# A change to a kernel

A Trainium2 kernel in raw Bass. Each change is traced through the code before it is run; then its result is given, and at the end why.

## The inputs

The reference program's inputs, by name, type and shape:

~~~text
x: float32 [6250, 32]
src: int32 [106250]
dst: int32 [106250]
edge_attr_3: float32 [106250, 3]
L0_gnn_g: float32 [32, 192]
L0_gnn_mu: float32 [6, 3]
L0_gnn_sigma: float32 [6, 3]
L0_gnn_root: float32 [32, 32]
L0_gnn_bias: float32 [32]
L1_gnn_W1_l: float32 [32, 64]
L1_gnn_b1: float32 [64]
L1_gnn_W1_r: float32 [32, 64]
L1_gnn_W2_l: float32 [64, 32]
L1_gnn_b2: float32 [32]
L1_gnn_W2_r: float32 [64, 32]
L2_gnn_stn1_w: float32 [125, 1, 64]
L2_gnn_stn1_b: float32 [64]
L2_gnn_stn2_w: float32 [125, 64, 64]
L2_gnn_stn2_b: float32 [64]
L2_gnn_stn3_w: float32 [64, 64]
L2_gnn_stn3_b: float32 [64]
L2_gnn_stn4_w: float32 [64, 3]
L2_gnn_stn4_b: float32 [3]
L2_gnn_conv_w: float32 [125, 32, 32]
L2_gnn_conv_b: float32 [32]
L3_gnn_W_l_in: float32 [64, 32]
L3_gnn_b_l_in: float32 [64]
L3_gnn_W_r_in: float32 [64, 32]
L3_gnn_W_l_out: float32 [32, 64]
L3_gnn_b_l_out: float32 [32]
L3_gnn_W_r_out: float32 [32, 64]
~~~

## The kernel

This version passes the check below. Parts that the changes do not touch are left out, as marked.

~~~python
from contextlib import ExitStack
import numpy as np
import concourse.bass as bass
from concourse import mybir
F32 = mybir.dt.float32
I32 = mybir.dt.int32
I16 = mybir.dt.int16
BF16 = mybir.dt.bfloat16
F16 = mybir.dt.float16
ALU = mybir.AluOpType
ACT = mybir.ActivationFunctionType
AX = mybir.AxisListType
ENG = mybir.EngineType
ds = bass.ds
P = 128
N = 6250
E = 106250
C = 32
NB = -(-N // P)
NP = NB * P
EP, EJ = P, 832
# ... lines 22 to 28 left out
G = 4
R = 4
STEP = G * R
TILES_N = -(-((E + NB * (P - 1)) // P) // STEP) * STEP
# ... lines 33 to 35 left out
RUN = 8
PAYW = RUN // 2 + 1
QUADS = P // RUN
TILES_D = -(-((E + (RUN - 1) * NB * NB + NB * (P - RUN)) // P + 1) // STEP) * STEP
UBD = 6
NTD = -(-((E + (RUN - 1) * NB * NB + NB * (P - RUN)) // P + 1) // (UBD * G))
assert NTD * UBD * G <= TILES_D
DSETS = TILES_D * QUADS // P
SSETS = -(-(((E + (RUN - 1) * NB * NB) // RUN + NB * (P - 1)) // P + 1) // 16) * 16
RUNW = 112
assert NT * TURN == TILES_N and NT % 2 == 0
CELLS = 64
TILES_C = -(-((E + CELLS * (P - 1)) // P) // STEP) * STEP
TD = TILES_D + STEP
TC = TILES_C + G
AW = C + 1
PER_BANK = 512 // AW
ABANKS = -(-NB // PER_BANK)
PER_BANK2 = 512 // (2 * AW)
ABANKS2 = -(-NB // PER_BANK2)
MQ = 8
MAPLEN = MQ * P
assert max(TILES_C, TILES_N, TILES_D, SSETS) <= MAPLEN
KS, KD = 5, 3
KW = KS ** KD
KG = 6
XW = KG * C
FAR = float(1 << 20)
RLOC, RSRC, RDLOC, RATT, RFRAC, RROWR, RROWC, RBLK, RW = 0, 1, 2, 3, 6, 9, 10, 11, 12
MSRC, MLOC, MATT, MGAU, MFRAC, MROWR, MROWC, META = 0, 1, 2, 5, 11, 14, 15, 16
DREC = XW + META
SRC, LOC, ATT, NEWP, FRAC, ROWR, ROWC, DW = 0, 1, 2, 5, 8, 11, 12, 13
# ... lines 68 to 71 left out
def build(nc, A, out, debug=None):
    ctx = ExitStack()
    with ctx:
        uniq = [0]
        def sb_in(c, name, shape, dt=F32):
            uniq[0] += 1
            return c.enter_context(nc.sbuf_tensor(f"{name}_{uniq[0]}", shape, dt))
        phase_sems = []
        def sem_in(c, name):
            uniq[0] += 1
            phase_sems.append(nc.alloc_semaphore(f"{name}_{uniq[0]}"))
            return phase_sems[-1]
# ... lines 84 to 87 left out
        def dram(name, shape, dt=F32):
            return nc.dram_tensor(name, shape, dt).ap()
# ... lines 90 to 96 stand in the diff
        src_d = dram("src_d", (P * TILES_D,))
        run_ids = dram("run_ids", (P * SSETS, PAYW))
        loc_s = dram("loc_s", (SSETS * RUN * P,), BF16)
        F1, F2 = 64, 32
        cell1 = dram("cell1", (P * TC, F1 + 4))
# ... lines 102 to 104 left out
        iota_f = sb_in(ctx, "iota_f", [P, P])
        ident = sb_in(ctx, "ident", [P, P])
        ident_b = sb_in(ctx, "ident_b", [P, P], BF16)
        before = sb_in(ctx, "before", [P, P])
        ones = sb_in(ctx, "ones", [P, P])
        lane_c = sb_in(ctx, "lane_c", [P, 1])
# ... lines 111 to 114 left out
        maps = {k: sb_in(ctx, f"maps_{k}", [1, tiles], I32) for k, tiles in (
# ... lines 116 to 119 left out
        tick = nc.alloc_semaphore("tick")
        def bcast(ap, shape):
            return ap.to_broadcast(shape)
        def sort_bases(then, c, totals):
            tot_i, nt, st, endt = c["tot_i"], c["nt"], c["st"], c["endt"]
            bins = totals.shape[-1]
            then(nc.vector.tensor_scalar(tot_i[:, :], totals, float(P - 1), None, ALU.add))
            then(nc.vector.tensor_scalar(tot_i[:, :], tot_i[:, :], 7, None, ALU.arith_shift_right))
            then(nc.vector.tensor_copy(nt[:, :], tot_i[:, :]))
# ... lines 129 to 134 stand in the diff
            then(nc.vector.tensor_tensor(cmp[:, :, B], bcast(endt[:, B].unsqueeze(1), [P, MQ, bins]),
                                         bcast(tau[:, :].unsqueeze(2), [P, MQ, bins]), ALU.is_le))
            then(nc.vector.tensor_reduce(tb[:, :], cmp[:, :, B], AX.X, ALU.add))
            then(nc.vector.tensor_scalar(tb[:, :], tb[:, :], float(bins - 1), None, ALU.min))
            if tag[0] == "c":
                then(nc.vector.tensor_copy(tbi[:, :], tb[:, :]))
                then(nc.vector.tensor_scalar(c["d0"][:, :], tbi[:, :], 4, None, ALU.arith_shift_right))
                then(nc.vector.tensor_scalar(c["d1"][:, :], tbi[:, :], 2, None, ALU.arith_shift_right))
# ... lines 143 to 160 stand in the diff
        def count_bins(v, c, key, bins):
            marks = c["marks"]
            for b in range(bins):
                if b >= 2:
                    v.wait_ge(c["counted"], b - 1)
                nc.vector.tensor_scalar(marks[b % 2][:, :], key, iota_f[:, b:b + 1], None, ALU.is_equal).then_inc(c["marked"], 1)
            nc.vector.memset(c["rank"][:, :], NOWHERE).then_inc(c["kept"], 1)
# ... lines 168 to 178 left out
        def keep_ranks(v, then, c, key, bins, tiles, row_out):
            marks, rank, pos, lane, half = c["marks"], c["rank"], c["pos"], c["lane"], c["rank"].shape[1] // 2
            def keep(b):
                v.wait_ge(c["ranked"], b + 1)
                v.wait_ge(c["kept"], b + 1)
# ... lines 184 to 226 left out
        def rank_pe(pe, c, bins):
            marks, half = c["marks"], c["rank"].shape[1] // 2
            pe.wait_ge(c["carried"], 1)
            for b in range(bins):
                pe.wait_ge(c["marked"], bins + b + 1)
                if b >= 2:
                    pe.wait_ge(c["kept"], b)
                for h in range(2):
                    at = ps[:, 4 + 2 * (b % 2) + h, 0:half]
# ... lines 236 to 239 left out
        def sort_pe(pe, c, bins):
            count_pe(pe, c, bins)
            pe.wait_ge(c["spread"], 1)
# ... lines 243 to 256 stand in the diff
            s["marks"] = [sb_in(c, f"mark{n}", [P, cols], BF16) for n in range(2)]
            s["parts"] = sb_in(c, "parts", [P, cols], F16)
# ... lines 259 to 270 left out
        def sort_consts(then, s):
# ... lines 272 to 276 left out
            then(nc.vector.tensor_tensor(s["twice"][:, :], ident[:, 0:CELLS], ident[:, CELLS:P], ALU.add))
            then(nc.vector.scalar_tensor_tensor(out=place[:, :], in0=ident[:, 0:CELLS], scalar=float(P), in1=ident[:, CELLS:P],
# ... lines 279 to 285 stand in the diff
        def cells_dve(then, pseudo, i0, frac, key):
            then(nc.vector.tensor_scalar(frac, pseudo, float(KS - 1), None, ALU.mult))
            then(nc.vector.tensor_scalar(i0, frac, 1.0, None, ALU.is_ge))
            then(nc.vector.scalar_tensor_tensor(out=i0, in0=frac, scalar=2.0, in1=i0, op0=ALU.is_ge, op1=ALU.add))
            then(nc.vector.scalar_tensor_tensor(out=i0, in0=frac, scalar=3.0, in1=i0, op0=ALU.is_ge, op1=ALU.add))
# ... lines 291 to 296 left out
        def chain(v, sem):
            at = [0]
            def then(ins):
                at[0] += 1
                ins.then_inc(sem, 1)
                v.wait_ge(sem, at[0])
# ... lines 303 to 332 left out
        def blank_tables(eng, sem, tables):
            parts, filled = 8, 0
            for table, pad, tiles in tables:
                groups = tiles // 2
                view = table.rearrange("(p t u) w -> p t (u w)", p=P, u=2)
# ... lines 338 to 351 left out
        with ExitStack() as c:
            src_i = sb_in(c, "src_i", [EP, EJ], I32)
            dst_i = sb_in(c, "dst_i", [EP, EJ], I32)
            att = sb_in(c, "att", [EP, EJ, 3])
            key = sb_in(c, "key", [EP, EJ])
# ... lines 357 to 409 left out
                def _(pool):
                    nc.gpsimd.iota(iota_i[:, :], [[1, P]], 0, 0).then_inc(s_io, 1)
                    nc.gpsimd.iota(lane_i[:, :], [[0, 1]], 0, 1).then_inc(s_io, 1)
                    nc.gpsimd.iota(tau_i[:, :], [[1, MQ]], 0, MQ).then_inc(s_io, 1)
                @block.tensor
                def _(pe):
                    sort_pe(pe, srt["r"], 50)
                    sort_pe(pe, srt["c1"], CELLS)
# ... lines 418 to 484 left out
                def _(act):
                    scatter_feed(act, rings, rec_n[:, :, RROWR], rec_n[:, :, :], 0, True)
                    act.wait_ge(s_var, 1)
                    nc.scalar.activation(std[:, :], var[:, :], ACT.Sqrt).then_inc(s_std, 1)
                    with act.Fori(1, NTURN) as i:
                        scatter_feed(act, rings, rec_n[:, :, RROWR], rec_n[:, :, :], i, False)
                @block.gpsimd
                def _(pool):
                    scatter_pool(pool, rings, rec_r, P * TILES_N)
# ... lines 494 to 560 left out
        NI, NID = TILES_N // STEP, TILES_D // STEP
# ... lines 562 to 568 left out
        def one_hot(oh, rec, t, word):
            return hot_of(oh, rec[:, ds(t, G), word])
        def block_ids(eng, key, t, top, count=G):
            _, ids = nc.values_load_multi_w_load_instructions(
                maps[key][0:1, ds(t, count)], engines=[eng], min_val=0, max_val=top,
                skip_runtime_bounds_check_because="the map's entries are bounded where it is made")
            return ids
        def place_by_runs(row_d):
            COLS = TILES_N
# ... lines 578 to 596 left out
                    def _(sp):
                        sp.dma_start(rec_s[:, :, :].rearrange("p t w -> p (t w)"), rec_r.rearrange("(p t) w -> p (t w)", p=P)).then_inc(s_ld, 16)
                        sp.dma_start(tb_i[:, :], map_dram["r"].rearrange("(p q) -> p q", q=MQ)).then_inc(s_ld, 16)
                        sp.dma_start(map_i[:, :], bcast(map_dram["r"].unsqueeze(0), [CELLS, MAPLEN])).then_inc(s_ld, 16)
                        sort_sp(sp, w, "d", "d")
                        sort_sp(sp, w2, "s", "s")
                        sp.wait_ge(s_ld, 48)
# ... lines 604 to 684 left out
        def split_planes(then, to, rows, rest, t=None):
# ... lines 686 to 700 left out
        def layer_norm(hT, kept=None, planes=None):
# ... lines 702 to 758 left out
                    def _(sp):
                        sp.wait_ge(s_h, 1)
# ... lines 761 to 777 left out
        def send_runs(planes):
            W = RUNW
            RING = 4
            UNROLL = 16
            HU = UNROLL // 2
# ... lines 783 to 787 left out
            with ExitStack() as c:
                loc, hot = sb_in(c, "loc", [P, 2, HU, RUN * P], BF16), sb_in(c, "hot", [P, RING, RUN * P], BF16)
# ... lines 790 to 792 left out
                s_hot, s_pick, s_fill, s_idx = (sem_in(c, n) for n in ("hot", "picked", "filled", "indexed"))
                with nc.Block() as block:
# ... lines 795 to 829 left out
                    def _(act):
                        def body(i, first):
                            for m in range(UNROLL):
                                k, u = i * UNROLL + m, m // HU
                                if m % HU == 0:
                                    if not first:
                                        act.wait_ge(sent[u], 16 * HU * i)
                                    nc.scalar.copy(idx[:, u, :], to_run[:, ds(i * UNROLL + m, HU)]).then_inc(s_idx, 1)
                                act.wait_ge(s_pick, k + 1 + RING)
                                nc.scalar.copy(rec[:, m, :].bitcast(BF16).rearrange("p (h w) -> p h w", h=2),
                                               ps[:, 2 * (m % RING):2 * (m % RING) + 2, 0:HR * W]).then_inc(s_fill, 1)
                        turns(act, TURNS, body)
                    @block.gpsimd
                    def _(pool):
                        last_row = nc.gpsimd.to_reg(DSETS * P - 1)
                        with pool.Fori(0, TURNS) as i:
                            for m in range(UNROLL):
                                u = m // HU
                                if m % HU == 0:
                                    pool.wait_ge(s_idx, 2 * i + u + 1)
                                    nc.gpsimd.sem_inc(tick, 1)
                                if m % 2 == 0:
                                    pool.wait_ge(s_fill, i * UNROLL + m + 2 + RING)
                                    nc.gpsimd.sem_inc(tick, 1)
# ... lines 854 to 856 left out
                                    bounds_check=last_row, oob_is_err=False).then_inc(sent[u], 16)
                        for u in range(2):
# ... lines 859 to 993 stand in the diff
                for b in range(DSETS):
# ... lines 995 to 999 left out
        def source_runs(pay, idx):
# ... lines 1001 to 1004 left out
            with ExitStack() as c:
# ... lines 1006 to 1008 left out
                loc, none = sb_in(c, "loc", [P, DSETS, RUN]), sb_in(c, "none", [P, DSETS, RUN])
                number, number_f = sb_in(c, "number", [P, DSETS], I32), sb_in(c, "number_f", [P, DSETS])
                map_i, of_tile = (h1[0:CELLS, MAPLEN * n:MAPLEN * n + TILES_D] for n in (1, 2))
                map_i = map_i.bitcast(I32)
                sel, shift = sb_in(c, "sel", [P, CH, CELLS]), sb_in(c, "shift", [P, DSETS])
                quads = sb_in(c, "quads", [CELLS, 2, CH * RUN, QUADS])
                locs, loc_tile = sb_in(c, "locs", [P, TILES_D]), sb_in(c, "loc_tile", [P, 8, P], BF16)
# ... lines 1016 to 1027 stand in the diff
                        sp.dma_start(runs[:, :, :], src_d.rearrange("(b p i) -> p b i", p=P, i=RUN)).then_inc(s_io, 16)
                        sp.wait_ge(s_empty, 2)
                        sp.dma_start(run_ids.rearrange("(p b) w -> p (b w)", p=P), empty[:, :, :].rearrange("p b w -> p (b w)")).then_inc(s_far, 16)
                        sp.wait_ge(s_loc_kept, 1)
                        sp.dma_start(loc_d.rearrange("(q p l) -> p q l", q=8, l=P), loc_tile[0:QT, :, :]).then_inc(s_locs_out, 16)
                        sp.wait_ge(s_io, 32)
# ... lines 1034 to 1039 stand in the diff
                    @block.tensor
                    def _(pe):
# ... lines 1042 to 1045 left out
                        pe.wait_ge(s_locs, 1)
                        for q in range(8):
                            tr = nc.tensor.transpose(ps[0:QT, 6 + q // 4, (q % 4) * P:(q % 4 + 1) * P], locs[:, q * QT:(q + 1) * QT], ident[:, :])
                        tr.then_inc(s_loc_turned, 1)
                        pe.wait_ge(s_kept, 1)
# ... lines 1051 to 1060 left out
                    def _(act):
                        act.wait_ge(s_tile, 1)
                        for ch, (b0, nb) in enumerate(chunks):
                            if ch >= 2:
                                act.wait_ge(s_shift, ch - 1)
                            nc.scalar.copy(quads[:, ch % 2, 0:nb * RUN, :],
                                           bcast(of_tile[:, b0 * RUN:(b0 + nb) * RUN].unsqueeze(2), [CELLS, nb * RUN, QUADS])).then_inc(s_quads, 1)
# ... lines 1068 to 1118 left out
                    def _(sp):
                        sp.dma_start(back[:, :, :], run_ids.rearrange("(b p) w -> p b w", p=P)).then_inc(s_io, 16)
                        sp.wait_ge(s_kept, 1)
                        sp.dma_start(loc_s.rearrange("(q r p) -> r q p", r=P, p=P), by_set[:, :, :]).then_inc(s_io, 16)
                        sp.wait_ge(s_io, 32)
# ... lines 1124 to 1134 left out
                    def _(pe):
                        pe.wait_ge(s_loc, 1)
                        for q in range(FULL_Q):
                            tr = nc.tensor.transpose(turned[:, q * P:(q + 1) * P], loc[:, q * P:(q + 1) * P], ident_b[:, :])
                        tr.then_inc(s_turned, 1)
# ... lines 1140 to 1143 left out
        def product(bank, rows, terms, sem=None):
# ... lines 1145 to 1153 left out
        def turn(bank, y, rows, sem):
            for j in range(7):
                tr = nc.tensor.transpose(ps[:, bank, j * rows:(j + 1) * rows], y[0:rows, j * P:(j + 1) * P], ident[0:rows, 0:rows])
            tr.then_inc(sem, 1)
# ... lines 1158 to 1164 left out
        def post_hidden(acc, h_nm, mean, wl, wr, b_in, vl, vr, b_out, planes, t_nm=None):
# ... lines 1166 to 1254 left out
        def post_rows(acc, mean, bias=None):
# ... lines 1256 to 1260 left out
                    def _(sp):
                        if bias is not None:
                            sp.dma_start(b_row[:, :], bcast(bias.unsqueeze(0), [P, C])).then_inc(s_b, 16)
                            sp.wait_ge(s_b, 16)
# ... lines 1265 to 1320 left out
                def then(ins):
                    at[0] += 1
                    ins.then_inc(k, 1)
                    v.wait_ge(k, 4 * ch + at[0])
# ... lines 1325 to 1342 left out
                    def _(sp):
                        sp.wait_ge(s_z, 2)
                        for to, what in ((bt[:, :], column(b1)), (w3[:, :], w_in), (b3[:, :], column(b_in)), (w4[:, 0:KD], w_out),
                                         (b4[:, 0:KD], bcast(b_out.unsqueeze(0), [P, KD]))):
                            sp.dma_start(to, what).then_inc(s_w, 16)
                        sp.wait_ge(s_w, 80)
# ... lines 1349 to 1369 left out
                    def _(act):
                        for e in range(2 * NCH):
                            act.wait_ge(s_low, e + 1)
                            nc.scalar.activation(low[:, :], low[:, :], ACT.Exp).then_inc(s_exp, 1)
# ... lines 1374 to 1838 left out
                s_hot = sem_in(c, "hot")
# ... lines 1840 to 1846 left out
                def through_zeros(first):
                    for q in range(ABANKS2):
                        mm = nc.tensor.matmul(ps[:, q, :], zero[:, 0:P], zero[:, :], start=first, stop=not first)
                    return mm
                with nc.Block() as block:
                    @block.sync
                    def _(sp):
                        with sp.Fori(0, TURNS) as i:
                            for m in range(UNROLL):
                                k, n = i * UNROLL + m, m % RING
                                sp.wait_ge(s_sum, k + 1)
                                sp.dma_start(got[:, n, :, :].rearrange("p g w -> p (g w)"), view[:, ds(k * G * W, G * W)]).then_inc(s_got[n], 16)
                    @block.scalar
                    def _(act):
                        with act.Fori(0, TURNS) as i:
                            for m in range(UNROLL):
                                k, n = i * UNROLL + m, m % RING
                                act.wait_ge(s_got[n], 16 * (2 * i + m // RING + 1))
                                nc.scalar.copy(part[:, n, :, 0, :], got[:, n, :, :]).then_inc(s_msg, 1)
# ... lines 1866 to 1908 left out
        def sum_messages(msgs, F, acc, beside):
            W = F + 1
            PITCH = 2 * AW
            RING = 10
            UNROLL = 2 * RING
# ... lines 1914 to 1925 left out
                def through_zeros(first):
                    for q in range(ABANKS2):
                        mm = nc.tensor.matmul(ps[:, q, :], zero[:, 0:P], zero[:, :], start=first, stop=not first)
                    return mm
                with nc.Block() as block:
                    @block.sync
                    def _(sp):
                        with sp.Fori(0, TURNS) as i:
                            for m in range(UNROLL):
                                k, n = i * UNROLL + m, m % RING
                                sp.wait_ge(s_sum, k + 1)
                                sp.dma_start(got[:, n, :, :].rearrange("p g w -> p (g w)"), view[:, ds(k * G * W, G * W)]).then_inc(s_got[n], 16)
                    @block.scalar
                    def _(act):
                        beside["act"](act)
                    @block.gpsimd
                    def _(pool):
                        beside["pool"](pool)
# ... lines 1944 to 1982 left out
            s["hot"], s["turned"], s["copied"], s["picked"] = (sem_in(c, n) for n in ("hot", "turned", "copied", "picked"))
# ... lines 1984 to 1991 left out
                    tr = nc.tensor.transpose(ps[:, m % 2, g * P:(g + 1) * P], s["oh"][:, m, g, :], ident[:, :])
# ... lines 1993 to 1995 left out
            nc.tensor.sem_inc(s["picked"], R)
# ... lines 1997 to 2025 left out
                    def _(sp):
                        load_weights(sp, s_w)
                        blank_tables(sp, s_blank, blank)
                    @block.vector
                    def _(v):
                        pick_hot(v, s, 0, 0, 0)
                        with v.Fori(0, NID) as i:
                            for n in range(R):
                                pick_hot(v, s, i * R + n + 1, i * STEP + (n + 1) * G, (n + 1) % R)
                    @block.tensor
                    def _(pe):
                        nc.tensor.sem_inc(filled, R)
                        pick_pe(pe, s, nodes, F, pitch, filled)
# ... lines 2039 to 2217 left out
        def place_cells(blank):
            T = slice(0, TILES_D)
            with ExitStack() as c:
                w = sort_own(c, sort_shared(c, TILES_D))
                i0, key, key_b = sb_in(c, "i0", [P, TILES_D, KD]), sb_in(c, "key", [P, TILES_D]), sb_in(c, "key_b", [P, TILES_D], BF16)
                k, s_blank = sem_in(c, "chain"), sem_in(c, "blanked")
                with nc.Block() as block:
                    @block.sync
                    def _(sp):
                        sort_sp(sp, w, "c2", "c")
                    @block.scalar
                    def _(act):
                        blank_tables(act, s_blank, blank)
                    @block.tensor
                    def _(pe):
                        sort_pe(pe, w, CELLS)
                    @block.vector
                    def _(v):
                        then = chain(v, k)
                        sort_consts(then, w)
                        new = rd[:, T, NEWP:NEWP + KD]
# ... lines 2239 to 2249 left out
        with ExitStack() as d:
            acc = sb_in(d, "acc", [KW + 1, NP])
            source_order_pass(acc, A["L2_gnn_stn1_w"].rearrange("k a o -> (k a) o"), A["L2_gnn_stn1_b"], h1[:, :], row_d)
# ... lines 2253 to 2258 stand in the diff
                for c2 in range(2):
                    sp.dma_start(w_sb[c2 * F1:(c2 + 1) * F1, 0:(KW - 1) * F1].rearrange("i (k o) -> i k o", o=F1),
                                 A["L2_gnn_stn2_w"][c2:c2 + KW - 1].rearrange("k i o -> i k o")).then_inc(sem, 16)
            acc = sb_in(d, "acc", [P, NB, AW])
# ... lines 2263 to 2266 left out
        with ExitStack() as c:
            acc_nm, t_nm = sb_in(c, "acc_nm", [P, NB, AW]), sb_in(c, "t_nm", [P, NB * 4])
            h_nm = sb_in(c, "h_rows", [P, NB, C + 1])
            planes = sb_in(c, "planes", [P, NB, RUNW], BF16)
            layer_norm(None, h_nm, planes)
            next_phase()
            with ExitStack() as d:
# ... lines 2274 to 2277 left out
                sums = sb_in(d, "sums", [P, NB, F1 + 1])
# ... lines 2279 to 2294 left out
        with ExitStack() as c:
# ... lines 2296 to 2311 left out
            with ExitStack() as d:
                acc = sb_in(d, "acc", [P, NB, AW])
# ... lines 2314 to 2316 left out
        with ExitStack() as c:
            acc_nm, h_nm = sb_in(c, "acc_nm", [P, NB, AW]), sb_in(c, "h_rows", [P, NB, C + 1])
            planes = sb_in(c, "planes", [P, NB, RUNW], BF16)
# ... lines 2320 to 2331 left out
            s_out = sem_in(c, "stored")
            with nc.Block() as block:
                @block.sync
                def _(sp):
                    full = N // P
                    sp.dma_start(out[0:full * P, :].rearrange("(b p) f -> p b f", p=P), x_nm[:, 0:full, :]).then_inc(s_out, 16)
                    sp.dma_start(out[full * P:N, :], x_nm[0:N - full * P, full, :]).then_inc(s_out, 16)
                    sp.wait_ge(s_out, 32)
# ... lines 2340 to 2360 left out
~~~

## The check

Each version is built for the chip and then run in the instruction-level simulator with its race detector on. The run must end, and the outputs must be finite and agree with the reference within bounds. A version can fail by a data race, a semaphore race, a deadlock, NaN or inf, wrong values, a read of memory that it has not written, or a refusal by the build. The simulator fills memory that was never written with NaN and refuses most reads of bytes that still belong to an earlier tile.

## Change 1, to the kernel above

~~~diff
--- before.py
+++ after.py
@@ -90,7 +90,7 @@
         ps = ctx.enter_context(nc.psum_tensor("ps", [P, 8, 512], F32))
         rec_d = dram("rec_d", (P * TILES_D, DREC))
         rec_r = dram("rec_r", (P * TILES_N, RW))
-        map_dram = {k: dram(f"map_{k}", (MAPLEN,), I32) for k in ("d", "da", "r", "ra", "s", "c1", "c2")}
+        map_dram = {k: dram(f"map_{k}", (MAPLEN,), I32) for k in ("d", "da", "db", "r", "ra", "s", "c1", "c2")}
         QW = C + 1 + 4
         run_rows = dram("run_rows", (P * TILES_D, RUNW // 2))
         loc_d = dram("loc_d", (P * TILES_D,), BF16)
@@ -129,6 +129,17 @@
             then(nc.vector.tensor_tensor_scan(out=endt[:, :], data0=ones[:, 0:bins], data1=nt[:, :], initial=0.0,
                                               op0=ALU.mult, op1=ALU.add))
             then(nc.vector.tensor_tensor(st[:, :], endt[:, :], nt[:, :], ALU.subtract))
+        def psum_address(then, c, tb, to, sets):
+            up = c["up"]
+            per, banks = (PER_BANK2, ABANKS2) if sets == 2 else (PER_BANK, ABANKS)
+            then(nc.vector.tensor_scalar(up[:, :], tb[:, :], float(per), None, ALU.is_ge))
+            for q in range(2, banks):
+                then(nc.vector.scalar_tensor_tensor(out=up[:, :], in0=tb[:, :], scalar=float(q * per), in1=up[:, :],
+                                                    op0=ALU.is_ge, op1=ALU.add))
+            then(nc.vector.tensor_scalar(up[:, :], up[:, :], float(512 - per * sets * AW), None, ALU.mult))
+            then(nc.vector.scalar_tensor_tensor(out=up[:, :], in0=tb[:, :], scalar=float(sets * AW), in1=up[:, :],
+                                                op0=ALU.mult, op1=ALU.add))
+            then(nc.vector.tensor_copy(to[:, :], up[:, :]))
         def sort_map(then, c, tag, bins):
             B, endt = slice(0, bins), c["endt"]
             cmp, tb, tbi = c["cmp"], c["tb"], c["tbi"]
@@ -143,18 +154,11 @@
                 then(nc.vector.scalar_tensor_tensor(out=tb[:, :], in0=c["d0"][:, :], scalar=5.0, in1=tb[:, :],
                                                     op0=ALU.mult, op1=ALU.add))
                 then(nc.vector.tensor_tensor(tb[:, :], tb[:, :], c["d1"][:, :], ALU.add))
-            elif tag != "s":
-                tba, up = c["tba"], c["up"]
-                sets = 2 if tag == "r" else 1
-                per, banks = (PER_BANK2, ABANKS2) if sets == 2 else (PER_BANK, ABANKS)
-                then(nc.vector.tensor_scalar(up[:, :], tb[:, :], float(per), None, ALU.is_ge))
-                for q in range(2, banks):
-                    then(nc.vector.scalar_tensor_tensor(out=up[:, :], in0=tb[:, :], scalar=float(q * per), in1=up[:, :],
-                                                        op0=ALU.is_ge, op1=ALU.add))
-                then(nc.vector.tensor_scalar(up[:, :], up[:, :], float(512 - per * sets * AW), None, ALU.mult))
-                then(nc.vector.scalar_tensor_tensor(out=up[:, :], in0=tb[:, :], scalar=float(sets * AW), in1=up[:, :],
-                                                    op0=ALU.mult, op1=ALU.add))
-                then(nc.vector.tensor_copy(tba[:, :], up[:, :]))
+            elif tag == "r":
+                psum_address(then, c, tb, c["tba"], 2)
+            elif tag == "d":
+                psum_address(then, c, tb, c["tba"], 1)
+                psum_address(then, c, tb, c["tbb"], 2)
             nc.vector.tensor_copy(tbi[:, :], tb[:, :]).then_inc(c["mapped"], 1)
         def halves_of(t):
             return t.rearrange("p (h j) -> p h j", h=2)
@@ -243,14 +247,15 @@
             nc.tensor.matmul(ps[:, 2, 0:CELLS], ones[0:CELLS, :], c["diag"][:, :], start=True, stop=True).then_inc(c["summed"], 1)
             rank_pe(pe, c, bins)
         def sort_sp(sp, c, tag, key):
-            made = [(tag, key, c["tbi"])] + ([(tag + "a", key + "a", c["tba"])] if tag in ("r", "d") else [])
+            made = [(tag, c["tbi"])] + ([(tag + "a", c["tba"])] if tag in ("r", "d") else []) + ([("db", c["tbb"])] if tag == "d" else [])
+            kept = [(tag, key)] + ([(tag + "a", key + "a")] if tag in ("r", "d") else [])
             sp.wait_ge(c["mapped"], 1)
-            for t, _, m in made:
+            for t, m in made:
                 sp.dma_start(map_dram[t].rearrange("(p q) -> p q", q=MQ), m[:, :]).then_inc(c["stored"], 16)
             sp.wait_ge(c["stored"], 16 * len(made))
-            for t, to, _ in made:
+            for t, to in kept:
                 sp.dma_start(maps[to][:, :], map_dram[t][0:maps[to].shape[1]].rearrange("(a q) -> a q", a=1)).then_inc(c["stored"], 16)
-            sp.wait_ge(c["stored"], 32 * len(made))
+            sp.wait_ge(c["stored"], 16 * (len(made) + len(kept)))
         def sort_shared(c, cols):
             s = {k: sb_in(c, k, [P, cols]) for k in ("rank", "total", "seen")}
             s["pos"], s["lane"] = sb_in(c, "pos", [P, cols], I32), sb_in(c, "lane", [P, cols], I32)
@@ -279,7 +284,7 @@
                                                 op0=ALU.mult, op1=ALU.add))
         def sort_own(c, shared):
             s = dict(shared)
-            s["tbi"], s["tba"] = sb_in(c, "tbi", [P, MQ], I32), sb_in(c, "tba", [P, MQ], I32)
+            s["tbi"], s["tba"], s["tbb"] = (sb_in(c, k, [P, MQ], I32) for k in ("tbi", "tba", "tbb"))
             s.update({k: sem_in(c, k) for k in ("marked", "counted", "kept", "spread", "summed", "carried", "ranked",
                                                 "mapped", "stored")})
             return s
@@ -859,135 +864,165 @@
                             pool.wait_ge(sent[u], 16 * HU * TURNS)
         def sum_runs(acc, planes=None):
             W = RUNW
+            GS = 8
+            RING = 6
+            TURNS = TILES_D // (GS * RING)
+            HALF_TURN = RING // 2
+            K = TURNS * RING
+            PAIR = 2 * AW
+            assert TURNS * RING * GS == TILES_D
             view = run_rows.rearrange("(t p) w -> p t w", p=P)
-            sums = ps[:, 0:ABANKS, :].rearrange("p b n -> p (b n)")
+            sums = ps[:, 0:ABANKS2, :].rearrange("p b n -> p (b n)")
             with ExitStack() as c:
-                got, oh = sb_in(c, "got", [P, R, G, W // 2]), sb_in(c, "oh", [P, R, G, P], BF16)
+                got, oh = sb_in(c, "got", [P, RING, GS, W // 2]), sb_in(c, "oh", [P, RING, GS, P], BF16)
                 zero = sb_in(c, "zero", [P, 512], BF16)
-                part = [got[:, n, :, :].bitcast(BF16) for n in range(R)]
-                s_got = [sem_in(c, f"got{n}") for n in range(R)]
+                part = [got[:, n, :, :].bitcast(BF16) for n in range(RING)]
+                s_got = [sem_in(c, f"got{n}") for n in range(RING)]
                 s_hot, s_sum, s_closed, s_zero, s_kept = (sem_in(c, n) for n in ("hot", "summed", "closed", "zeroed", "kept"))
                 if planes is not None:
-                    table = sb_in(c, "table", [P, ABANKS * 512], BF16)
+                    table = sb_in(c, "table", [P, ABANKS2 * 512], BF16)
                     s_table = sem_in(c, "table")
-                    loc, node_hot = sb_in(c, "loc", [P, R, G * P], BF16), sb_in(c, "node_hot", [P, R, G * P], BF16)
-                    both = sb_in(c, "both", [P, R, G, 2, KD])
-                    s_loc = [sem_in(c, f"loc{n}") for n in range(R)]
-                    s_node, s_pick, s_here, s_there, s_new = (sem_in(c, n) for n in ("node_hot", "picked", "here", "there", "new"))
+                    loc, node_hot = sb_in(c, "loc", [P, RING, GS * P], BF16), sb_in(c, "node_hot", [P, RING, GS * P], BF16)
+                    here, there = (sb_in(c, n, [P, RING, GS, KD]) for n in ("here", "there"))
+                    s_loc = [sem_in(c, f"loc{n}") for n in range(RING)]
+                    s_node, s_pick, s_here, s_part, s_there, s_with, s_new = (sem_in(c, n) for n in (
+                        "node_hot", "picked", "here", "there_part", "there", "with_here", "new"))
                 def through_zeros(first):
-                    for q in range(ABANKS):
+                    for q in range(ABANKS2):
                         mm = nc.tensor.matmul(ps[:, q, :], zero[:, 0:P], zero[:, :], start=first, stop=not first)
                     return mm
                 with nc.Block() as block:
                     @block.sync
                     def _(sp):
-                        with sp.Fori(0, NID) as i:
-                            for n in range(R):
-                                k, t = i * R + n, i * STEP + n * G
+                        with sp.Fori(0, TURNS) as i:
+                            for n in range(RING):
+                                k = i * RING + n
                                 if planes is not None:
-                                    sp.wait_ge(s_node, k + 1)
-                                    sp.dma_start(loc[:, n, :], bcast(loc_d[ds(t * P, G * P)].unsqueeze(0), [P, G * P])).then_inc(s_loc[n], 16)
                                     sp.wait_ge(s_there, k + 1)
                                 sp.wait_ge(s_sum, k + 1)
-                                sp.dma_start(got[:, n, :, :], view[:, ds(t, G), :]).then_inc(s_got[n], 16)
+                                sp.dma_start(got[:, n, :, :], view[:, ds(k * GS, GS), :]).then_inc(s_got[n], 16)
                     @block.scalar
                     def _(act):
                         if planes is None:
                             return
-                        for q in range(ABANKS):
-                            b0, nb = q * PER_BANK, min(PER_BANK, NB - q * PER_BANK)
-                            nc.scalar.copy(table[:, q * 512:q * 512 + nb * AW].rearrange("p (b w) -> p b w", w=AW)[:, :, 0:12],
+                        for q in range(ABANKS2):
+                            b0, nb = q * PER_BANK2, min(PER_BANK2, NB - q * PER_BANK2)
+                            nc.scalar.copy(table[:, q * 512:q * 512 + nb * PAIR].rearrange("p (b w) -> p b w", w=PAIR)[:, :, 0:12],
                                            planes[:, b0:b0 + nb, 3 * AW:3 * AW + 12]).then_inc(s_table, 1)
+                        with act.Fori(0, TURNS) as i:
+                            for n in range(RING):
+                                k = i * RING + n
+                                act.wait_ge(s_pick, k + 1)
+                                nc.scalar.dma_start(loc[:, n, :], bcast(loc_d[ds(k * GS * P, GS * P)].unsqueeze(0),
+                                                                        [P, GS * P])).then_inc(s_loc[n], 16)
                     @block.tensor
                     def _(pe):
-                        def pick(i, n, at):
-                            k = i * R + n
-                            pe.wait_ge(s_node, k + 1 + R)
-                            pe.wait_ge(s_here, k + 1)
-                            for g in range(G):
-                                mm = nc.tensor.matmul(ps[:, 6 + n % 2, g * 12:(g + 1) * 12], node_hot[:, n, g * P:(g + 1) * P],
-                                                      table[:, ds(at[g], 12)], start=True, stop=True)
-                            mm.then_inc(s_pick, 1)
-                        def turn(i, last):
-                            at = block_ids(ENG.PE, "da", i * STEP, ABANKS * 512 - AW, STEP if last or planes is None else STEP + G)
-                            for n in range(R):
-                                k = i * R + n
-                                if planes is not None and not (last and n == R - 1):
-                                    pick(i + (n + 1) // R, (n + 1) % R, at[(n + 1) * G:(n + 2) * G])
+                        pe.wait_ge(s_zero, 1)
+                        through_zeros(True)
+                        nc.tensor.sem_inc(s_sum, RING)
+                        if planes is not None:
+                            nc.tensor.sem_inc(s_pick, RING)
+                            pe.wait_ge(s_table, ABANKS2)
+                        with pe.Fori(0, TURNS) as i:
+                            for n in range(RING):
+                                k, of = i * RING + n, n % HALF_TURN * GS
+                                if n % HALF_TURN == 0:
+                                    at = block_ids(ENG.PE, "db", k * GS, ABANKS2 * 512 - PAIR, HALF_TURN * GS)
+                                if planes is not None:
+                                    pe.wait_ge(s_node, k + 1)
+                                    pe.wait_ge(s_here, k + 1)
+                                    for g in range(GS):
+                                        mm = nc.tensor.matmul(ps[:, 7, n % 2 * 128 + g * 12:n % 2 * 128 + (g + 1) * 12],
+                                                              node_hot[:, n, g * P:(g + 1) * P], table[:, ds(at[of + g], 12)],
+                                                              start=True, stop=True)
+                                    mm.then_inc(s_pick, 1)
                                 pe.wait_ge(s_got[n], 16 * (i + 1))
                                 pe.wait_ge(s_hot, k + 1)
-                                for g in range(G):
-                                    for q in range(3):
-                                        mm = nc.tensor.matmul(sums[:, ds(at[n * G + g], AW)], oh[:, n, g, :], part[n][:, g, q * AW:(q + 1) * AW],
-                                                              start=False, stop=False)
+                                for g in range(GS):
+                                    nc.tensor.matmul(sums[:, ds(at[of + g], PAIR)], oh[:, n, g, :], part[n][:, g, 0:PAIR],
+                                                     start=False, stop=False)
+                                    mm = nc.tensor.matmul(sums[:, ds(at[of + g], AW)], oh[:, n, g, :], part[n][:, g, PAIR:PAIR + AW],
+                                                          start=False, stop=False)
                                 mm.then_inc(s_sum, 1)
-                        pe.wait_ge(s_zero, 1)
-                        through_zeros(True)
-                        nc.tensor.sem_inc(s_sum, R)
-                        if planes is not None:
-                            nc.tensor.sem_inc(s_pick, R)
-                            pe.wait_ge(s_table, ABANKS)
-                            pick(0, 0, block_ids(ENG.PE, "da", 0, ABANKS * 512 - AW))
-                        with pe.Fori(0, NID - 1) as i:
-                            turn(i, False)
-                        turn(NID - 1, True)
-                        pe.wait_ge(s_sum, NID * R + R)
+                        pe.wait_ge(s_sum, K + RING)
                         through_zeros(False).then_inc(s_closed, 1)
                     @block.vector
                     def _(v):
-                        def node(i, n):
-                            k = i * R + n
-                            v.wait_ge(s_loc[n], 16 * (i + 1))
-                            v.wait_ge(s_pick, k + 1)
-                            nc.vector.tensor_scalar(node_hot[:, n, :], loc[:, n, :], lane_c[:, 0:1], None, ALU.is_equal).then_inc(s_node, 1)
-                        def hot(i, n):
-                            v.wait_ge(s_sum, i * R + n + 1)
-                            one_hot(oh[:, n, :, :], rd, i * STEP + n * G, LOC).then_inc(s_hot, 1)
-                        def coordinates(i, n):
-                            k = i * R + n
-                            v.wait_ge(s_new, 2 * i + 2)
-                            v.wait_ge(s_got[n], 16 * (i + 1))
-                            nc.vector.tensor_reduce(both[:, n, :, 1, :],
-                                                    part[n][:, :, 3 * AW:3 * AW + 12].rearrange("p g (q f) -> p g f q", q=3)[:, :, 0:KD, :],
-                                                    AX.X, ALU.add).then_inc(s_there, 1)
-                            v.wait_ge(s_pick, k + 1 + R)
-                            nc.vector.tensor_reduce(both[:, n, :, 0, :],
-                                                    ps[:, 6 + n % 2, 0:G * 12].rearrange("p (g q f) -> p g f q", g=G, q=3)[:, :, 0:KD, :],
+                        def hots(i, n):
+                            k = i * RING + n
+                            if planes is not None:
+                                v.wait_ge(s_loc[n], 16 * (i + 1))
+                                v.wait_ge(s_pick, k + 1)
+                                nc.vector.tensor_scalar(node_hot[:, n, :], loc[:, n, :], lane_c[:, 0:1], None, ALU.is_equal).then_inc(s_node, 1)
+                            v.wait_ge(s_sum, k + 1)
+                            nc.vector.tensor_tensor(oh[:, n, :, :], bcast(iota_f[:, :].unsqueeze(1), [P, GS, P]),
+                                                    bcast(rd[:, ds(k * GS, GS), LOC].unsqueeze(2), [P, GS, P]), ALU.is_equal).then_inc(s_hot, 1)
+                        def keep_here(i, n):
+                            k = i * RING + n
+                            v.wait_ge(s_pick, k + 1 + RING)
+                            v.wait_ge(s_with, k + 1)
+                            at = n % 2 * 128
+                            nc.vector.tensor_reduce(here[:, n, :, :],
+                                                    ps[:, 7, at:at + GS * 12].rearrange("p (g q f) -> p g f q", g=GS, q=3)[:, :, 0:KD, :],
                                                     AX.X, ALU.add).then_inc(s_here, 1)
-                            if n == R - 1:
-                                new, att = (rd[:, ds(i * STEP, STEP), w:w + KD] for w in (NEWP, ATT))
-                                here, there = (both[:, :, :, q, :].rearrange("p r g f -> p (r g) f") for q in range(2))
-                                v.wait_ge(s_here, k + 3)
-                                nc.vector.tensor_tensor(new, here, att, ALU.add).then_inc(s_new, 1)
-                                v.wait_ge(s_new, 2 * i + 3)
-                                v.wait_ge(s_there, k + 1 + R)
-                                nc.vector.tensor_tensor(new, new, there, ALU.subtract).then_inc(s_new, 1)
-                        def turn(i, last):
-                            for n in range(R):
-                                if planes is not None and not (last and n >= R - 2):
-                                    node(i + (n + 2) // R, (n + 2) % R)
-                                if not (last and n == R - 1):
-                                    hot(i + (n + 1) // R, (n + 1) % R)
-                                if planes is not None:
-                                    coordinates(i, n)
                         nc.vector.memset(zero[:, :], 0.0).then_inc(s_zero, 1)
-                        if planes is not None:
-                            nc.vector.sem_inc(s_node, R)
+                        if planes is None:
+                            with v.Fori(0, TURNS) as i:
+                                for n in range(RING):
+                                    hots(i, n)
+                        else:
+                            AHEAD = 3
+                            def turn(i, last):
+                                for n in range(RING):
+                                    if not last or n + AHEAD < RING:
+                                        hots(i + (n + AHEAD) // RING, (n + AHEAD) % RING)
+                                    keep_here(i, n)
                             nc.vector.sem_inc(s_here, 2)
-                            nc.vector.sem_inc(s_there, R)
-                            nc.vector.sem_inc(s_new, 2)
-                            node(0, 0)
-                            node(0, 1)
-                        hot(0, 0)
-                        with v.Fori(0, NID - 1) as i:
-                            turn(i, False)
-                        turn(NID - 1, True)
+                            for n in range(AHEAD):
+                                hots(0, n)
+                            with v.Fori(0, TURNS - 1) as i:
+                                turn(i, False)
+                            turn(TURNS - 1, True)
                         v.wait_ge(s_closed, 1)
-                        for q in range(ABANKS):
-                            nb = min(PER_BANK, NB - q * PER_BANK)
-                            nc.vector.tensor_copy(acc[:, q * PER_BANK:q * PER_BANK + nb, :],
-                                                  ps[:, q, 0:nb * AW].rearrange("p (b w) -> p b w", w=AW)).then_inc(s_kept, 1)
-                        v.wait_ge(s_kept, ABANKS)
+                        for q in range(ABANKS2):
+                            nb = min(PER_BANK2, NB - q * PER_BANK2)
+                            nc.vector.tensor_copy(acc[:, q * PER_BANK2:q * PER_BANK2 + nb, :],
+                                                  ps[:, q, 0:nb * PAIR].rearrange("p (b w) -> p b w", w=PAIR)[:, :, 0:AW]).then_inc(s_kept, 1)
+                        for q in range(ABANKS2):
+                            nb = min(PER_BANK2, NB - q * PER_BANK2)
+                            to = acc[:, q * PER_BANK2:q * PER_BANK2 + nb, :]
+                            v.wait_ge(s_kept, q + 1)
+                            nc.vector.tensor_tensor(to, to, ps[:, q, 0:nb * PAIR].rearrange("p (b w) -> p b w", w=PAIR)[:, :, AW:PAIR],
+                                                    ALU.add).then_inc(s_kept, 1)
+                        v.wait_ge(s_kept, 2 * ABANKS2)
+                    @block.gpsimd
+                    def _(pool):
+                        if planes is None:
+                            return
+                        nc.gpsimd.sem_inc(s_there, RING)
+                        nc.gpsimd.sem_inc(s_part, RING)
+                        nc.gpsimd.sem_inc(s_with, RING)
+                        nc.gpsimd.sem_inc(s_new, 1)
+                        with pool.Fori(0, TURNS) as i:
+                            for n in range(RING):
+                                k = i * RING + n
+                                new, att = (rd[:, ds(k * GS, GS), w:w + KD] for w in (NEWP, ATT))
+                                pool.wait_ge(s_got[n], 16 * (i + 1))
+                                pool.wait_ge(s_new, k + 1)
+                                nc.gpsimd.sem_inc(tick, 1)
+                                hi, mid, lo = (part[n][:, :, 3 * AW + 4 * q:3 * AW + 4 * q + KD] for q in range(3))
+                                nc.gpsimd.tensor_tensor(there[:, n, :, :], hi, mid, ALU.add).then_inc(s_part, 1)
+                                pool.wait_ge(s_part, k + 1 + RING)
+                                nc.gpsimd.sem_inc(tick, 1)
+                                nc.gpsimd.tensor_tensor(there[:, n, :, :], there[:, n, :, :], lo, ALU.add).then_inc(s_there, 1)
+                                pool.wait_ge(s_here, k + 3)
+                                nc.gpsimd.sem_inc(tick, 1)
+                                nc.gpsimd.tensor_tensor(new, here[:, n, :, :], att, ALU.add).then_inc(s_with, 1)
+                                pool.wait_ge(s_with, k + 1 + RING)
+                                pool.wait_ge(s_there, k + 1 + RING)
+                                nc.gpsimd.sem_inc(tick, 1)
+                                nc.gpsimd.tensor_tensor(new, new, there[:, n, :, :], ALU.subtract).then_inc(s_new, 1)
+                        pool.wait_ge(s_new, K + 1)
         def job_send_ids(pay, idx, sent, blank, s_blank):
             def pool(eng):
                 last_row = nc.gpsimd.to_reg(P * SSETS - 1)
@@ -1016,12 +1051,14 @@
                 empty = sb_in(c, "empty", [P, SSETS, PAYW])
                 k, s_srcs, s_turned, s_kept, s_io, s_ld, s_num, s_tile, s_shift, s_took, s_empty, s_far, s_quads = (sem_in(c, n) for n in (
                     "chain", "srcs", "turned", "kept", "stored", "loaded", "number", "of_tile", "shift", "taken", "emptied", "far", "quads"))
-                s_locs, s_loc_turned, s_loc_kept, s_locs_out = (sem_in(c, n) for n in ("locs", "locs_turned", "locs_kept", "locs_stored"))
+                s_locs, s_loc_turned, s_loc_kept, s_locs_out, s_map = (sem_in(c, n) for n in (
+                    "locs", "locs_turned", "locs_kept", "locs_stored", "map_loaded"))
                 OFF = 3 * 512
                 with nc.Block() as block:
                     @block.sync
                     def _(sp):
                         sp.dma_start(map_i, bcast(map_dram["d"][0:TILES_D].unsqueeze(0), [CELLS, TILES_D])).then_inc(s_ld, 16)
+                        sp.dma_start(maps["db"][:, :], map_dram["db"][0:TILES_D].rearrange("(a q) -> a q", a=1)).then_inc(s_map, 16)
                         sp.wait_ge(s_kept, 1)
                         sp.dma_start(src_d.rearrange("(q p l) -> p q l", q=8, l=P), by_tile[0:QT, :, :]).then_inc(s_io, 16)
                         sp.wait_ge(s_io, 16)
@@ -1034,6 +1071,7 @@
                         sp.wait_ge(s_ld, 16)
                         sp.wait_ge(s_far, 16)
                         sp.wait_ge(s_locs_out, 16)
+                        sp.wait_ge(s_map, 16)
                     @block.gpsimd
                     def _(pool):
                         nc.gpsimd.iota(number[:, :], [[P, DSETS]], 0, 1).then_inc(s_num, 1)
@@ -2253,6 +2291,7 @@
         early.close()
         next_phase()
         rd = sb_in(ctx, "rd", [P, TD, DW])
+        maps["db"] = sb_in(ctx, "maps_db", [1, TILES_D], I32)
         with ExitStack() as d:
             w_sb = sb_in(d, "w_stn2", [P, WS * F1])
             def load_weights(sp, sem):
~~~

### Trace

1. Hunks in order.
- `map_dram` gains `"db"`.
- `psum_address` is factored out of `sort_map`; tag `"d"` now fills `tba` (sets 1) and `tbb` (sets 2).
- `sort_sp` stores `tbb` to `map_dram["db"]`; waits on `stored` are recounted.
- `sort_own` allocates `tbb`.
- `sum_runs` is rewritten: GS 8, RING 6, sums in banks 0..ABANKS2-1, picks in bank 7, `loc` DMA on ScalarE, coordinates on GpSimd, new semaphores `s_part`, `s_with`.
- `source_runs` loads `maps["db"]` on `s_map` and waits for it.
- `maps["db"]` is allocated after `rd`.

2. Constants. NB = 49, AW = 33, PER_BANK2 = 512 // 66 = 7, ABANKS2 = 7, PAIR = 66. TILES_D: (106250 + 16807 + 5880) // 128 + 1 = 1008, a multiple of 16. TURNS = 1008 // 48 = 21, and 21·48 = 1008, so the assert holds. K = 126. Sums occupy banks 0 to 6, which leaves bank 7 alone for the picks.

3. Map. `psum_address` with sets 2 gives 66·b + 50·(b // 7); block 48 gives 3168 + 300 = 3468, under the bound 3584 - 66 = 3518, and 396 + 66 ≤ 512 keeps each output within one bank. `up` is reused, but each step goes through `then`, so `tba` is complete before `up` is rewritten. For `"d"`, `made` has 3 entries and `kept` 2: waits at 48 and 80, each the full count of DMAs issued. Tag `"s"` gives 16 and 32. `maps["db"]` is loaded in `source_runs` with `sp.wait_ge(s_map, 16)`; the call order of `source_runs` and `sum_runs` is left out.

4. Sums. `through_zeros(True)` writes all 512 columns of banks 0 to 6 with `start=True`, so later `start=False` matmuls accumulate. Planes 0 and 1 go to columns 0:66, plane 2 adds onto 0:33, and the closing add folds `AW:PAIR` into `acc`. The add for bank q waits `s_kept ≥ q + 1`. Only VectorE increments it; q = 0 needs copy 0, and q = 6 needs 7 counts. Adds follow all seven copies on the queue, so early add increments could only fill the count if an add completed before an older copy; the in-order queue makes that remote, and it is noted as minor. `table` is read only at `at..at+12`, the columns that ScalarE copies.

5. Deadlock? Initial counts: `s_sum`, `s_pick`, `s_there`, `s_part`, `s_with` 6; `s_here` 2; `s_new` 1. `s_node` has lost its pre-increment, and `pe.wait_ge(s_node, k + 1)` matches that.
- ScalarE load k waits `s_pick ≥ k + 1`, meaning pick k-6 is done; that pick waited for node k-6, so `loc[:, n]` is free.
- VectorE order: hots 0, 1, 2, 3, keep 0, hots 4, keep 1, hots 5, keep 2, hots 6, keep 3. Hots 6 needs pick 0 and sum 0, both reachable. Hots k+3 needs sum k-3, which on PE follows pick k-3, needing only keep k-5.
- Last turn: hots 123..125 at n = 0..2, then keeps only. PE ends at `s_sum` 132, GpSimd at `s_new` 127.
No cycle appears.

6. SBUF slots. `got[:, n]` reload waits `s_there ≥ k + 1` (the `lo` add of k-6, which followed `s_part`) and `s_sum ≥ k + 1`. `here[:, n]` rewrite waits `s_with ≥ k + 1`. GpSimd reads `here` after `s_here ≥ k + 3`, that is keep k. `there[:, n]` is rewritten after `s_new ≥ k + 1`, the subtract of k-1. Every GpSimd read of a prior GpSimd write has a wait, and all its operands are in SBUF. The `rd` writes touch words `NEWP..NEWP+2`, the VectorE read touches `LOC`: different bytes. These close.

7. Bank 7. The removed code alternated banks: `ps[:, 6 + n % 2, ...]`. The new code alternates only columns of one bank: PE writes `ps[:, 7, n % 2 * 128 + g * 12 : ...]`, VectorE reads `ps[:, 7, at:at + GS * 12]`. Can pick k+1 overlap keep k?
- Pick k waits `s_node ≥ k + 1` and `s_here ≥ k + 1`. With `s_here` starting at 2, that means keeps up to k-2 are done.
- Pick 0: passes at once on `s_here`, writes columns 0:96, `s_pick` becomes 7.
- Keep 0: waits `s_pick ≥ 7`, reads columns 0:96 on 128 partitions.
- Pick 1: waits `s_here ≥ 2`, already met by the pre-increment, and `s_node ≥ 2`, met in the prologue before keep 0. Between picks 0 and 1 PE waits only `s_got[0]` and `s_hot ≥ 1`, neither tied to keep 0. It writes columns 128:224 on 128 partitions.
- Middle, k = 60: pick 61 waits `s_here ≥ 62` (keep 59) and node 61, issued by hots 61 before keep 58. Keep 60 waits only `s_pick ≥ 67`. Unordered again.
- Last: pick 125 against keep 124, the same gap.
In the other direction, keep k never waits for pick k+1. So a TensorE write and a VectorE read share bank 7 in all four quadrants with no semaphore between them.

8. Do disjoint columns excuse it? The Trainium skill, "PSUM — Partial Sum Buffer", states that two engines on one bank and quadrant collide whether they touch the same bytes or separate columns, and that guards must be by bank and quadrant, not by address. The `start=True` of pick k+1 clears bits only, so the data of slot k survives; the fault is the conflict itself. The wait of two slots back was sufficient only while the slots were separate banks.

9. Build risks. `block_ids` now loads 24 ids at a time against 20 before; the Trainium skill does not say how many PE registers are available, so this remains open. SBUF grows: `loc`, `node_hot`, `oh` 12 KiB each, `got` 10.5 KiB, `table` 7 KiB, `maps_db` about 4 KiB; the total cannot be formed from the printed lines. GpSimd bf16 operands start at elements 99, 103, 107, element aligned.

10. Weighing. Counts, slots and addresses close. The bank 7 conflict is unordered on every trip of any `sum_runs` call that passes `planes`, starting with pick 1 against keep 0; those calls are left out, but the branch exists for them. There are 125 such pairs. A refusal over registers or space would come earlier but is not shown by the printed lines. The forecast is a data race: a PSUM bank conflict in bank 7.

Verdict before the run: it fails with a data race (chance of passing: 27 in 100).

### Result

The version failed with a data race.

~~~text
PsumBankConflict: PSUM bank conflict (core 0): DVE READ(ps) and the earlier PE WRITE(ps) both use PSUM bank 7, partitions 0-31, and nothing orders them: the earlier instruction is PE instruction #18366 and engine DVE is only synchronized with PE instructions through #18342.
Prior Instruction I-22989 :  PE Matmult out=[dt.float32@ps_set+3796:[[4096, 128], [1, 12]]] in=[dt.bfloat16@table_514_set:R[PE_tmp_22987][[3584, 128], [1, 12]], dt.bfloat16@node_hot_517_set+1920:[[6144, 128], [1, 128]]] start_tensor_calc=True stop_tensor_calc=True tile_size=(128, 128) tile_position=(0, 0)  update:S[picked_527]++1
Current Instruction I-23536 : DVE TensorReduce wait:S[with_here_531]>=R[DVE_tmp_23533] out=[dt.float32@here_518_set:[[144, 128], [1, 24]]] in=[dt.float32@ps_set+3584:[[4096, 128], [12, 8], [1, 3], [4, 3]]] op=AluOpType.add axis=AxisListType.X  update:S[here_528]++1
~~~

## Trying a fix

Step 7 found this: the PE write at ps+3796 is column 212 of bank 7, slot 1's last pick; the DVE read at ps+3584 is slot 0's keep. With one bank left, pick k must wait for keep k-1, so `s_here` must reach `k + 2`.

~~~diff
--- before.py
+++ after.py
@@ -931,5 +931,5 @@
                                 if planes is not None:
                                     pe.wait_ge(s_node, k + 1)
-                                    pe.wait_ge(s_here, k + 1)
+                                    pe.wait_ge(s_here, k + 2)
                                     for g in range(GS):
                                         mm = nc.tensor.matmul(ps[:, 7, n % 2 * 128 + g * 12:n % 2 * 128 + (g + 1) * 12],
~~~

Pick k now follows keep k-1, and keep k already follows pick k, so bank 7 alternates strictly. The two pre-counted units admit pick 0; pick 125 needs 127, which keep 124 supplies. Keep k-1 needs pick k-1, an old `s_with` and hots k+2, whose pick and sum are k-4, so no cycle appears. A later fault in the GpSimd chain or the closing adds may have been hidden; the printed waits there close. Chance of passing: 85 in 100.

The patched version passed the check.

The run confirms that ordering pick k behind keep k-1 removes the conflict, and the space and deadlock risks did not appear; the patched version was not run on a chip. It cures the fault with no more order than bank 7 needs. Given up is the overlap of pick k+1 with keep k, so the column ranges `n % 2 * 128` no longer provide double buffering.

## Why change 1 failed

The deciding rule comes from the Trainium skill, "PSUM — Partial Sum Buffer": PSUM must be guarded by bank and quadrant, not by address. Before the change, `ps[:, 6 + n % 2, ...]` put neighbouring picks in two banks, and that alone made the two-back wait enough. On a chip, that page reports, an overlap gives a collision error and wrong reads (not run on a chip).

The trace in hindsight. Step 7 decided it, with step 8 supplying the rule.

Two words were false, neither affecting the finding. Step 7: "Keep 60 waits only `s_pick ≥ 67`"; it also waits `s_with ≥ 61`, the GpSimd add of 54, which does not order it against pick 61. Step 5: "needing only keep k-5"; pick k-3 also waits `s_node ≥ k - 2`.

The runs settle step 9: registers and space did not stop the build. Step 4's minor `s_kept` doubt falls away: the add increments are ordered after the copy increments that the waits count, and the patched version keeps those lines and passes. Steps 3 and 10 rested on left-out call sites; the message shows that the `planes` branch runs.

To carry over. When a PSUM double buffer moves from two banks to two column ranges of one bank, recount the waits: a wait two slots back no longer suffices by itself, and each read must also be ordered against the next slot's matmul in that bank and quadrant, for example by letting the matmul wait for the immediately preceding read.
